# A change to a kernel

A Trainium2 kernel in raw Bass. Each change is traced through the code before it is run; then its result is given, and at the end why.

## The inputs

From the reference program:

~~~python
kernel_name = 'mk_conv_seq_d2_conv_nhwc768_r2_0c302d'
_drawn_inputs = setup_inputs
def setup_inputs(seed: int=0):
    np.random.seed(seed)
    _w = jnp.asarray
    def _rec_inputs():
        import jax
        import jax.numpy as jnp
        _gk = jax.random.key(seed)
        x = -2.692e-05 + 0.9999 * jax.random.normal(jax.random.fold_in(_gk, 1), (4, 45, 90, 384), jnp.float32)
        return x
    x = _rec_inputs()
    def _L0_conv_setup():
        import jax, jax.numpy as jnp
        import numpy as np
        NUM_BLOCKS = 8
        BLOCK = 48
        FACTOR = 1
        LAM = 0.01
        FRAC = 1.0
        SCALE = 0.02
        def _softshrink(v, lam):
            return jnp.where(v > lam, v - lam, jnp.where(v < -lam, v + lam, 0.0))
        key = jax.random.key(seed)
        k1, k2, k3, k4, k5 = jax.random.split(key, 5)
        B, H, W, C = (4, 45, 90, 384)
        x = jax.random.normal(k1, (B, H, W, C), jnp.float32)
        w1 = SCALE * jax.random.normal(k2, (2, NUM_BLOCKS, BLOCK, BLOCK * FACTOR), jnp.float32)
        b1 = SCALE * jax.random.normal(k3, (2, NUM_BLOCKS, BLOCK * FACTOR), jnp.float32)
        w2 = SCALE * jax.random.normal(k4, (2, NUM_BLOCKS, BLOCK * FACTOR, BLOCK), jnp.float32)
        b2 = SCALE * jax.random.normal(k5, (2, NUM_BLOCKS, BLOCK), jnp.float32)
        return {'x': x, 'w1': w1, 'b1': b1, 'w2': w2, 'b2': b2}
    _L0_conv_all = _L0_conv_setup()
    _L0_conv_in = {k: v for k, v in _L0_conv_all.items() if k in ('w1', 'b1', 'w2', 'b2')}
    del _L0_conv_all
    def _L1_conv_setup():
        import jax, jax.numpy as jnp
        import numpy as np
        NUM_BLOCKS = 8
        SPARSITY = 0.01
        HARD_FRAC = 1.0
        HSF = 1
        SCALE = 0.02
        def _softshrink(v, lam):
            return jnp.sign(v) * jnp.maximum(jnp.abs(v) - lam, 0.0)
        key = jax.random.key(seed)
        ks = jax.random.split(key, 5)
        B, H, W, C = (4, 45, 90, 384)
        nb, bs = (NUM_BLOCKS, C // NUM_BLOCKS)
        x = jax.random.normal(ks[0], (B, H, W, C), jnp.float32)
        w1 = SCALE * jax.random.normal(ks[1], (2, nb, bs, bs * HSF), jnp.float32)
        b1 = SCALE * jax.random.normal(ks[2], (2, nb, bs * HSF), jnp.float32)
        w2 = SCALE * jax.random.normal(ks[3], (2, nb, bs * HSF, bs), jnp.float32)
        b2 = SCALE * jax.random.normal(ks[4], (2, nb, bs), jnp.float32)
        return {'x': x, 'w1': w1, 'b1': b1, 'w2': w2, 'b2': b2}
    _L1_conv_all = _L1_conv_setup()
    _L1_conv_in = {k: v for k, v in _L1_conv_all.items() if k in ('w1', 'b1', 'w2', 'b2')}
    del _L1_conv_all
    return {'x': x, 'L0_conv_w1': _L0_conv_in['w1'], 'L0_conv_b1': _L0_conv_in['b1'], 'L0_conv_w2': _L0_conv_in['w2'], 'L0_conv_b2': _L0_conv_in['b2'], 'L1_conv_w1': _L1_conv_in['w1'], 'L1_conv_b1': _L1_conv_in['b1'], 'L1_conv_w2': _L1_conv_in['w2'], 'L1_conv_b2': _L1_conv_in['b2']}
def setup_inputs(seed=0):
    import zlib
    import numpy as np
    out = dict(_drawn_inputs(seed))
    spreads = {}
    factors = {'L0_conv_w1': 8.0,
     'L0_conv_b1': 8.0,
     'L0_conv_w2': 8.0,
     'L0_conv_b2': 8.0,
     'L1_conv_w1': 4.64,
     'L1_conv_b1': 8.0,
     'L1_conv_w2': 3.845,
     'L1_conv_b2': 3.753}
    for name, (base, spread) in spreads.items():
        noise = np.random.default_rng([zlib.crc32(name.encode()), seed]).standard_normal(out[name].shape)
        drawn = base * np.exp(spread * noise) if base else spread * noise
        out[name] = jnp.asarray(drawn.astype(out[name].dtype))
    for name, factor in factors.items():
        out[name] = (out[name] * factor).astype(out[name].dtype)
    return out
~~~

## The kernel

This version passes the check below. Parts that the changes do not touch are left out, as marked.

~~~python
from contextlib import ExitStack
import numpy as np
import concourse.bass as bass
from concourse import mybir
F32 = mybir.dt.float32
F32R = mybir.dt.float32r
ALU = mybir.AluOpType
ACT = mybir.ActivationFunctionType
B, H, W, C = 4, 45, 90, 384
KW = (H // 2 + 1)
KWP = KW + 1
BS = 48
NBLK = C // BS
LAM = 0.01
HH = H // 2 + 1
T2 = 64
PR = T2 + H
SUBS = 2
ITERS = B // SUBS
STEPK = 4
STEPS = KWP // STEPK
NM = STEPK * H
HP = (H + 1) // 2
FCH = 2
NFC = -(-HP // FCH)
XCH = 9
NXC = H // XCH
def constants():
    w, kw = np.arange(W), np.arange(KWP)
    h, kh = np.arange(H), np.arange(H)
    norm = 1 / np.sqrt(H * W)
    live = (kw < KW)
    parts = {}
    def put(name, rows):
        full = np.zeros((128, rows.shape[1]))
        full[: rows.shape[0]] = rows
        parts[name] = full
    aw = 2 * np.pi * np.outer(w, kw) / W
    put("w_fwd", np.concatenate([np.cos(aw) * live, np.sin(aw) * live], 1))
    ah = 2 * np.pi * np.outer(h, kh) / H
    co, si = np.cos(ah) * norm, np.sin(ah) * norm
    pair = lambda a, b: np.stack([a, b], 1).reshape(2 * H, H)
    put("h_cas", pair(co + si, co - si))
    put("h_re", pair(co, -si))
    put("h_im", pair(-si, -co))
    ci, sn = -np.cos(ah.T) * norm, -np.sin(ah.T) * norm
    real = np.concatenate([ci[:, :HH], sn[:, :HH]], 1)
    up = np.zeros((PR, 2 * HH))
    up[T2:] = real
    put("u0_lo", real)
    put("u0_hi", up)
    both = np.zeros((PR, 2 * H))
    both[:H] = np.concatenate([ci, sn], 1)
    both[T2:] = np.concatenate([-sn, ci], 1)
    put("u1", both)
    for name, weight, sign in (("w_pos", live * 1.0, -1), ("w_neg", live * 1.0, 1), ("w_one", live * np.where(kw == 0, 1.0, 2.0), -1)):
        rows = np.stack([np.cos(aw.T) * weight[:, None], sign * np.sin(aw.T) * weight[:, None]], 1).reshape(2 * KWP, W)
        put(name, np.concatenate([rows, rows], 0))
    put("ident", np.eye(128))
    sign = np.ones((128, 1))
    sign[BS:2 * BS] = -1
    put("sign", sign)
    at, where = 0, {}
    for name, a in parts.items():
        where[name] = (at, a.shape[1])
        at += a.shape[1]
    return np.concatenate(list(parts.values()), 1).astype(np.float32), where
class Ring:
    def __init__(self, slots, uses):
        self.uses, self.total, self.count = uses, [0] * slots, {}
        for phase, (n, adds) in uses.items():
            for c, add in enumerate(adds):
                self.total[c % n] += add
                self.count[phase, c] = self.total[c % n]
    def slot(self, phase, c):
        return c % self.uses[phase][0]
    def landed(self, it, phase, c):
        return it * self.total[self.slot(phase, c)] + self.count[phase, c]
    def vacant(self, it, phase, c):
        before = self.count[phase, c] - self.uses[phase][1][c]
        return it * self.total[self.slot(phase, c)] + before if before else None
    def ended(self, it, phase):
        n, adds = self.uses[phase]
        last = {c % n: c for c in range(len(adds))}
        return [(k, self.landed(it, phase, c)) for k, c in last.items()]
def schedule():
    order = []
    def groups(kind, l, s):
        n = 4 if kind == "fwd" else 2
        return [(kind, l, s, tuple(range(j, min(j + n, HP)))) for j in range(0, HP, n)]
    def plain(gs):
        for g in gs:
            half[0] ^= 1
            order.append(g + (half[0],))
    half = [1]
    def middle(l, s, light, start, late=(), g0=None, j0=None):
        light = list(light)
        def gap(i, h):
            if (i, -h) >= start and light:
                order.append(light.pop(0) + (h,))
        for i in range(STEPS):
            order.append(("a", l, s, i))
            if i == 0 and j0:
                order.append(("j0",) + j0)
            gap(i, 1)
            order.append(("b", l, s, i))
            if i:
                order.append(("d", l, s, i - 1))
            order.append(("c", l, s, i))
            if i:
                order.append(("t", l, s, i - 1))
            gap(i, 0)
            if i:
                order.append(("e", l, s, i - 1))
        half[0] = 0
        plain(light + list(late))
        if g0:
            order.append(("g0",) + g0)
        order.extend((k, l, s, STEPS - 1) for k in "dte")
    plain(groups("fwd", 0, 0))
    order.append(("g0", 0, 0))
    middle(0, 0, groups("fwd", 0, 1), (0, -1), g0=(0, 1))
    middle(0, 1, groups("inv", 0, 0), (1, -1), groups("fwd", 1, 0), g0=(1, 0), j0=(0, 0))
    middle(1, 0, groups("inv", 0, 1), (0, 0), groups("fwd", 1, 1), g0=(1, 1), j0=(0, 1))
    middle(1, 1, groups("inv", 1, 0), (0, 0), j0=(1, 0))
# ... lines 126 to 128 left out
def spectral_layers(nc, x, l0_w1, l0_b1, l0_w2, l0_b2, l1_w1, l1_b1, l1_w2, l1_b2, const, out, where):
    ctx = ExitStack()
    with ctx:
        sb = lambda name, shape, dt=F32: ctx.enter_context(nc.sbuf_tensor(name, shape, dt))
        sem = lambda name: ctx.enter_context(nc.semaphore(name))
        scr_f = [nc.dram_tensor(f"scr_f{s}", (H, 2 * KWP, C), F32, kind="Internal").ap() for s in range(SUBS)]
        scr_i = [[nc.dram_tensor(f"scr_i{l}{s}", (2, 2 * KWP, (HH, H)[l], C), F32, kind="Internal").ap()
                  for s in range(SUBS)] for l in range(2)]
        img = [sb(f"img{s}", [128, H, C]) for s in range(SUBS)]
        cst = sb("cst", [128, const.shape[1]])
        K = {n: cst[:, a:a + m] for n, (a, m) in where.items()}
        iw_hi = {n: sb(f"{n}_hi", [128, W], F32R) for n in ("w_pos", "w_neg", "w_one")}
        iw_lo = {n: sb(f"{n}_lo", [128, W], F32R) for n in ("w_pos", "w_neg", "w_one")}
        w1 = [sb("w1_0", [2 * BS + 1, NBLK // 2, 2 * BS]), sb("w1_1", [2 * BS + 1, NBLK, 2 * BS])]
        w2 = [sb("w2_0", [2 * BS + 1, NBLK // 2, 2 * BS]), sb("w2_1", [2 * BS + 1, NBLK, 2 * BS])]
        fring = sb("fring", [128, 2, FCH, C])
        jring = sb("jring", [128, 2, 2, C], F32R)
        with nc.sbuf_tensor("grow", [128, STEPK, C], F32) as grow, nc.sbuf_tensor("z", [128, 2, 2 * C], F32) as z:
            pass
        jmore = sb("jmore", [128, 4, 2, C], F32R)
        zf = z[:, :, :].rearrange("p k (j c) -> p k j c", c=C)
        fslots = [fring[:, 0], fring[:, 1], zf[:, 0], zf[:, 1]]
        jslots = [jring[:, 0], jring[:, 1]] + [jmore[:, k] for k in range(4)]
        xt = sb("xt", [2 * BS + 1, NBLK, NM])
        o1 = sb("o1", [2 * BS + 1, NBLK, NM])
        clip = sb("clip", [112, 2, 2 * NM])
        ss = sb("ss", [112, 4, STEPK * 2, T2])
        spec = sb("spec", [128, STEPK, C])
        et = sb("et", [128, 2, 2, C], F32R)
        ps = ctx.enter_context(nc.psum_tensor("ps", [128, 8, 512], F32))
        c_ld, w_ld, w_ok = sem("const_loaded"), sem("weights_loaded"), sem("weights_ready")
        img_clr = [sem(f"img{s}_cleared") for s in range(SUBS)]
        grow_clr, jmore_clr = sem("grow_cleared"), sem("jmore_cleared")
        ps_clr, wfix = sem("psum_cleared"), sem("weights_cleared")
        x_ld = [[sem(f"x{s}_{k}_loaded") for k in range(NXC)] for s in range(SUBS)]
        x_first = [sem(f"x_first_{k}_loaded") for k in range(NXC)]
        y_st = [[sem(f"y{s}_{k}_stored") for k in range(NXC)] for s in range(SUBS)]
        fw_mm, fw_copy = sem("fw_product"), sem("fw_copied")
        f_st = [sem(f"f_slot{k}_stored") for k in range(4)]
        mid = []
        for l in range(2):
            m = {n: sem(f"l{l}_{n}") for n in ("a_mm", "b_mm", "c_mm", "d_mm", "t_mm", "e_mm", "a_act", "a_dve",
                                               "b_act", "b_dve", "c_act", "c_dve", "d_clip", "d_ss", "t_act", "t_dve",
                                               "e_hi", "e_lo", "g_ld")}
            m["e_st"] = [sem(f"l{l}_e_slot{k}_stored") for k in range(2)]
            mid.append(m)
        j_ld = [sem(f"j_slot{k}_loaded") for k in range(6)]
        iw_mm, iw_add = sem("iw_product"), sem("iw_added")
        f_adds = [32] * (NFC - 1) + [16]
        f_ring = Ring(4, {(0, 0): (4, f_adds), (0, 1): (2, f_adds), (1, 0): (4, f_adds), (1, 1): (4, f_adds)})
        JC = (-(-HH // 2), HP)
        j_ring = Ring(6, {(0, 0): (2, [16] * JC[0]), (0, 1): (2, [16] * JC[0]),
                          (1, 0): (2, [16] * JC[1]), (1, 1): (6, [16] * JC[1])})
        jobs_of = lambda l, c: min(2 * c + 2, HP) if l == 0 else c + 1
        order = schedule()
        def fw_count(it, l, s):
            return (it * 2 + l) * SUBS + s
        def mid_count(it, s, i):
            return (it * SUBS + s) * STEPS + i
        def inv_rows(l, j):
            if l == 0:
                return [j, H - j] if j else [0]
            return [2 * j, 2 * j + 1][: H - 2 * j]
        def dve_copy(dst, src):
            return nc.vector.tensor_copy(dst, src)
        def dve_relu(dst, src):
            return nc.vector.tensor_scalar(dst, src, 0.0, None, ALU.max)
        def dve_mid(dve, l, s, it):
            m, nb = mid[l], (2, 4)[l]
            def d_ss(n):
                for q in range(nb):
                    dve.wait_ge(m["d_clip"], n * nb + q + 1)
                    rows = (2 * BS, T2 + BS)[l]
                    for r in range(2):
                        part = slice(r * NM, (r + 1) * NM)
                        dst = ss[0:rows, 2 * q + r, 0:STEPK, 0:H] if l == 0 else ss[0:rows, q, r:2 * STEPK:2, 0:H]
                        last = nc.vector.scalar_tensor_tensor(
                            out=dst, in0=clip[0:rows, q, part].rearrange("p (k m) -> p k m", m=H), scalar=2 * LAM,
                            in1=ps[0:rows, 4 + q, part].rearrange("p (k m) -> p k m", m=H), op0=ALU.min, op1=ALU.subtract)
                    last.then_inc(m["d_ss"], 1)
            def e_lo(n):
                for q in range(nb):
                    dve.wait_ge(m["e_hi"], n * nb + q + 1)
                    rows = (T2 + 2 * HH, 2 * H)[l]
                    nc.vector.tensor_tensor(et[0:rows, q % 2, 1, :], ps[0:rows, 4 + q, 0:C],
                                            et[0:rows, q % 2, 0, :].bitcast(F32), ALU.subtract).then_inc(m["e_lo"], 1)
            def first(i):
                n = mid_count(it, s, i)
                for q in range(1, nb, 2):
                    a_copy(dve, dve_copy, l, n, q, "a_dve")
                for q in range(1, nb, 2):
                    b_copy(dve, dve_copy, l, n, q, "b_dve")
                for q in range(1, nb, 2):
                    c_relu(dve, dve_relu, l, n, q, "c_dve")
            def rest(i):
                n = mid_count(it, s, i)
                d_ss(n)
                for q in range(1, nb, 2):
                    t_copy(dve, dve_copy, l, n, q, "t_dve")
                e_lo(n)
            def both(i, second):
                n, o = mid_count(it, s, i), mid_count(it, s, i - 1)
                for q in range(1, nb, 2):
                    a_copy(dve, dve_copy, l, n, q, "a_dve")
                d_ss(o)
                for q in range(1, nb, 2):
                    b_copy(dve, dve_copy, l, n, q, "b_dve")
                for q in range(1, nb, 2):
                    t_copy(dve, dve_copy, l, o, q, "t_dve")
                for q in range(1, nb, 2):
                    c_relu(dve, dve_relu, l, n, q, "c_dve")
                e_lo(o)
            skewed(dve, first, rest, both)
        def copy_fwd(eng, it, l, s, j, half):
            ph, c = fw_count(it, l, s), j // FCH
            rows = T2 + 2 * KWP if 2 * j + 1 < H else 2 * KWP
            if f_ring.vacant(it, (l, s), c) is not None:
                eng.wait_ge(f_st[f_ring.slot((l, s), c)], f_ring.vacant(it, (l, s), c))
            eng.wait_ge(fw_mm, ph * HP + j + 1)
            dst, src = fslots[f_ring.slot((l, s), c)][0:rows, j % FCH, :], ps[0:rows, 4 * half + j % 4, 0:C]
            nc.scalar.activation(dst, src, ACT.Copy).then_inc(fw_copy, 1)
        def load_x(eng, b, s, k, loaded):
            eng.dma_start(img[s][0:W, k * XCH:(k + 1) * XCH, :],
                          x[b, k * XCH:(k + 1) * XCH].rearrange("h w c -> w h c")).then_inc(loaded, 16)
        def a_copy(eng, copy, l, n, q, done):
            nb = (2, 4)[l]
            eng.wait_ge(mid[l]["a_mm"], n * nb + q + 1)
            if l == 0:
                dst, src = z[0:PR, q, 0:C], ps[0:PR, q, 0:C]
            else:
                dst = z[0:PR, q // 2, :].rearrange("p (b r c) -> p b r c", r=2, c=BS)[:, :, q % 2, :]
                src = ps[0:PR, q, 0:C].rearrange("p (b c) -> p b c", c=BS)
            copy(dst, src).then_inc(mid[l][done], 1)
        def b_copy(eng, copy, l, n, q, done):
            nb = (2, 4)[l]
            eng.wait_ge(mid[l]["b_mm"], n * nb + q + 1)
            pair, b0, bank = (q, 0, 2 + q) if l == 0 else (q // 2, 4 * (q % 2), q)
            dst = xt[0:2 * BS, b0:b0 + 4, pair * 2 * H:(pair + 1) * 2 * H].rearrange("p b (k m) -> p b k m", k=2)
            src = ps[0:2 * BS, bank, :].rearrange("p (b k m) -> p b k m", b=4, k=2)[:, :, :, 0:H]
            copy(dst, src).then_inc(mid[l][done], 1)
        def c_relu(eng, relu, l, n, q, done):
            nb = (2, 4)[l]
            eng.wait_ge(mid[l]["c_mm"], n * nb + q + 1)
            dst = o1[0:2 * BS, 2 * q:2 * q + 2, :].rearrange("p b n -> p (b n)")
            relu(dst, ps[0:2 * BS, q, 0:2 * NM]).then_inc(mid[l][done], 1)
        def t_copy(eng, copy, l, n, q, done):
            nb = (2, 4)[l]
            eng.wait_ge(mid[l]["t_mm"], n * nb + q + 1)
            if l == 0:
                dst, src = spec[0:PR, q, :], ps[0:PR, 6 + q, 0:C]
            else:
                dst = spec[0:PR, q, :].rearrange("p (b c) -> p b c", c=BS)
                src = ps[0:PR, 4 + q, :].rearrange("p (b c) -> p b c", c=T2)[:, :, 0:BS]
            copy(dst, src).then_inc(mid[l][done], 1)
        def act_copy(dst, src):
            return nc.scalar.activation(dst, src, ACT.Copy)
        def act_relu(dst, src):
            return nc.scalar.activation(dst, src, ACT.Relu)
        def stage_copies(eng, kind, copy, relu, l, n, parity):
            name = "act" if parity == 0 else "dve"
            for q in range(parity, (2, 4)[l], 2):
                if kind == "a":
                    a_copy(eng, copy, l, n, q, "a_" + name)
                elif kind == "b":
                    b_copy(eng, copy, l, n, q, "b_" + name)
                elif kind == "c":
                    c_relu(eng, relu, l, n, q, "c_" + name)
                elif kind == "t":
                    t_copy(eng, copy, l, n, q, "t_" + name)
        block = ctx.enter_context(nc.Block())
        @block.sync
        def _(sp):
            def load_g(it, l, s, i):
                rows = scr_f[s].rearrange("h (e k) c -> (h e) k c", e=2)
                sp.dma_start(grow[0:2 * H, :, :], rows[:, i * STEPK:(i + 1) * STEPK, :]).then_inc(mid[l]["g_ld"], 16)
            def load_j(it, l, s, c):
                rows = scr_i[l][s].rearrange("e q h c -> (e q) h c")
                h0, h1 = 2 * c, min(2 * c + 2, (HH, H)[l])
                k = j_ring.slot((l, s), c)
                sp.dma_start(jslots[k][0:4 * KWP, 0:h1 - h0, :].bitcast(F32), rows[:, h0:h1, :]).then_inc(j_ld[k], 16)
            for k in range(NXC):
                sp.wait_ge(img_clr[0], k + 1)
                load_x(sp, 0, 0, k, x_first[k])
            for it in range(ITERS):
                for kind, l, s, *what in order:
                    m, nb, ph = mid[l], (2, 4)[l], fw_count(it, l, s)
                    if kind == "g0":
                        for k, n in f_ring.ended(it, (l, s)):
                            sp.wait_ge(f_st[k], n)
                        if (l, s) == (0, 1):
                            sp.wait_ge(m["a_mm"], (mid_count(it, 0, 0) + STEPS) * nb)
                        sp.wait_ge(grow_clr, it + 1)
                        load_g(it, l, s, 0)
                    if kind == "a" and what[0] + 1 < STEPS:
                        sp.wait_ge(m["a_mm"], (mid_count(it, s, what[0]) + 1) * nb)
                        load_g(it, l, s, what[0] + 1)
                    if kind == "e":
                        i = what[0]
                        for q in range(nb):
                            sp.wait_ge(m["e_lo"], mid_count(it, s, i) * nb + q + 1)
                            if l == 0:
                                for t in range(2):
                                    kk = STEPK * i + 2 * q + t
                                    dst = scr_i[0][s][:, 2 * kk:2 * kk + 2].rearrange("e u h c -> (u h) e c")
                                    sp.dma_start(dst, et[t * T2:t * T2 + 2 * HH, q % 2, :, :].bitcast(F32)).then_inc(m["e_st"][q % 2], 16)
                            else:
                                kk = STEPK * i + q
                                dst = scr_i[1][s][:, 2 * kk:2 * kk + 2].rearrange("e u h c -> (u h) e c")
                                sp.dma_start(dst, et[0:2 * H, q % 2, :, :].bitcast(F32)).then_inc(m["e_st"][q % 2], 16)
                    if kind == "fwd":
                        jobs = what[0]
                        for c in range(jobs[0] // FCH, jobs[-1] // FCH + 1):
                            j0, j1 = c * FCH, min((c + 1) * FCH, HP)
                            sp.wait_ge(fw_copy, ph * HP + j1)
                            k = f_ring.slot((l, s), c)
                            for t in range(2):
                                n = len(range(2 * j0 + t, min(2 * j1, H), 2))
                                if n:
                                    dst = scr_f[s][2 * j0 + t:2 * j0 + t + 2 * n - 1:2].rearrange("h q c -> q h c")
                                    sp.dma_start(dst, fslots[k][t * T2:t * T2 + 2 * KWP, 0:n, :]).then_inc(f_st[k], 16)
                    if kind == "j0":
                        for k in range(2):
                            sp.wait_ge(m["e_st"][k], (mid_count(it, s, 0) + STEPS) * 32)
                        if (l, s) != (0, 0):
                            sp.wait_ge(iw_mm, ph * HP)
                        for c in range(j_ring.uses[l, s][0]):
                            load_j(it, l, s, c)
                    if kind == "inv":
                        R, jobs = j_ring.uses[l, s][0], what[0]
                        for c in range(R, JC[l]):
                            if jobs[0] < jobs_of(l, c - R) <= jobs[-1] + 1:
                                sp.wait_ge(iw_mm, ph * HP + jobs_of(l, c - R))
                                load_j(it, l, s, c)
        @block.gpsimd
        def _(pool):
            clears = [(img[0][T2:128, k * XCH:(k + 1) * XCH, :], 0.0, img_clr[0]) for k in range(3)]
            clears += [(t[:, :, :], 0.0, wfix) for t in (w1[0], w1[1], w2[0], w2[1])]
            clears += [(ss[:, :, :, :], 0.0, wfix), (xt[2 * BS:2 * BS + 1, :, :], 1.0, wfix), (o1[2 * BS:2 * BS + 1, :, :], 1.0, wfix),
                       (jring[4 * KWP:128, :, :, :].bitcast(F32), 0.0, wfix)]
            clears += [(img[1][T2:128, k * XCH:(k + 1) * XCH, :], 0.0, img_clr[1]) for k in range(NXC)]
            done = {}
            for t, v, which in clears:
                done[which.name] = done.get(which.name, 0) + 1
                nc.gpsimd.memset(t, v).then_inc(which, 1)
                pool.wait_ge(which, done[which.name])
            pool.wait_ge(c_ld, 16)
            for n in iw_hi:
                nc.gpsimd.tensor_copy(iw_hi[n][:, :], K[n]).then_inc(w_ok, 1)
            pool.wait_ge(w_ok, 3)
            for n in iw_hi:
                nc.gpsimd.tensor_tensor(iw_lo[n][:, :], K[n], iw_hi[n][:, :].bitcast(F32), ALU.subtract).then_inc(w_ok, 1)
            pool.wait_ge(w_ld, 16 * 18)
            for t in (w1[1], w2[1]):
                v = t[0:2 * BS, :, 0:BS]
                nc.gpsimd.tensor_scalar(v, v, K["sign"][0:2 * BS, :], None, ALU.mult).then_inc(w_ok, 1)
            for n, t in enumerate(w2):
                pool.wait_ge(w_ok, 8 + n)
                v = t[2 * BS:2 * BS + 1, :, :]
                nc.gpsimd.tensor_scalar(v, v, LAM, None, ALU.add).then_inc(w_ok, 1)
            for k in range(NXC):
                load_x(pool, 1, 1, k, x_ld[1][k])
            for it in range(ITERS):
                for s in range(SUBS):
                    ph = fw_count(it, 1, s)
                    for k in range(NXC + 1):
                        if k < NXC:
                            pool.wait_ge(iw_add, ph * HP + min(-(-(k + 1) * XCH // 2), HP))
                            pool.dma_start(out[it * SUBS + s, k * XCH:(k + 1) * XCH].rearrange("h w c -> w h c"),
                                           img[s][0:W, k * XCH:(k + 1) * XCH, :]).then_inc(y_st[s][k], 16)
                        if k > 0 and it + 1 < ITERS:
                            pool.wait_ge(y_st[s][k - 1], 16 * (it + 1))
                            load_x(pool, (it + 1) * SUBS + s, s, k - 1, x_ld[s][k - 1])
            for s in range(SUBS):
                for k in range(NXC):
                    pool.wait_ge(y_st[s][k], 16 * ITERS)
        @block.scalar
        def _(act):
            act.dma_start(cst[:, :], const).then_inc(c_ld, 16)
            act.wait_ge(wfix, 4)
            n = 2 * BS
            for t, a, b in ((w1[0], l0_w1, l0_b1), (w2[0], l0_w2, l0_b2)):
                for j in range(2):
                    act.dma_start(t[j * BS:(j + 1) * BS, :, j * BS:(j + 1) * BS],
                                  a[0, j::2].rearrange("n i o -> i n o")).then_inc(w_ld, 16)
                act.dma_start(t[n:n + 1, :, :], b[0:1].rearrange("a (q j) o -> a q (j o)", j=2)).then_inc(w_ld, 16)
            for t, a, b in ((w1[1], l1_w1, l1_b1), (w2[1], l1_w2, l1_b2)):
                for i in range(2):
                    for o in range(2):
                        act.dma_start(t[i * BS:(i + 1) * BS, :, o * BS:(o + 1) * BS],
                                      a[i ^ o].rearrange("n i o -> i n o")).then_inc(w_ld, 16)
                for o in range(2):
                    act.dma_start(t[n:n + 1, :, o * BS:(o + 1) * BS], b[o:o + 1]).then_inc(w_ld, 16)
            act.wait_ge(ps_clr, 1)
            for it in range(ITERS):
                for kind, l, s, *what in order:
                    m, nb = mid[l], (2, 4)[l]
                    if kind == "fwd":
                        for j in what[0]:
                            copy_fwd(act, it, l, s, j, what[1])
                    if kind in ("a", "b", "c", "t"):
                        stage_copies(act, kind, act_copy, act_relu, l, mid_count(it, s, what[0]), 0)
                    if kind == "d":
                        n, rows = mid_count(it, s, what[0]), (2 * BS, T2 + BS)[l]
                        for q in range(nb):
                            if q >= 2:
                                act.wait_ge(m["d_ss"], n * nb + q - 1)
                            act.wait_ge(m["d_mm"], n * nb + q + 1)
                            act_relu(clip[0:rows, q % 2, :], ps[0:rows, 4 + q, 0:2 * NM]).then_inc(m["d_clip"], 1)
                    if kind == "e":
                        n, rows = mid_count(it, s, what[0]), (T2 + 2 * HH, 2 * H)[l]
                        for q in range(nb):
                            act.wait_ge(m["e_mm"], n * nb + q + 1)
                            if (s, what[0]) != (0, 0) or q >= 2:
                                act.wait_ge(m["e_st"][q % 2], 32 * n + 16 * (q // 2))
                            act_copy(et[0:rows, q % 2, 0, :], ps[0:rows, 4 + q, 0:C]).then_inc(m["e_hi"], 1)
        @block.vector
        def _(dve):
            nc.vector.memset(ps[:, :, :], 0.0).then_inc(ps_clr, 1)
            dve.wait_ge(img_clr[0], 3)
            for k in range(3, NXC):
                nc.vector.memset(img[0][T2:128, k * XCH:(k + 1) * XCH, :], 0.0).then_inc(img_clr[0], 1)
            for it in range(ITERS):
                nc.vector.memset(grow[T2:128, :, :], 0.0).then_inc(grow_clr, 1)
                for kind, l, s, *what in order:
                    m, nb, ph = mid[l], (2, 4)[l], fw_count(it, l, s)
                    if (kind, l, s) == ("j0", 1, 1):
                        dve.wait_ge(m["e_mm"], (mid_count(it, s, 0) + STEPS) * nb)
                        nc.vector.memset(jmore[4 * KWP:128, :, :, :].bitcast(F32), 0.0).then_inc(jmore_clr, 1)
                    if kind in ("a", "b", "c", "t"):
                        stage_copies(dve, kind, dve_copy, dve_relu, l, mid_count(it, s, what[0]), 1)
                    if kind == "d":
                        n, rows = mid_count(it, s, what[0]), (2 * BS, T2 + BS)[l]
                        for q in range(nb):
                            dve.wait_ge(m["d_clip"], n * nb + q + 1)
                            for r in range(2):
                                part = slice(r * NM, (r + 1) * NM)
                                dst = ss[0:rows, 2 * q + r, 0:STEPK, 0:H] if l == 0 else ss[0:rows, q, r:2 * STEPK:2, 0:H]
                                last = nc.vector.scalar_tensor_tensor(
                                    out=dst, in0=clip[0:rows, q % 2, part].rearrange("p (k m) -> p k m", m=H), scalar=2 * LAM,
                                    in1=ps[0:rows, 4 + q, part].rearrange("p (k m) -> p k m", m=H), op0=ALU.min, op1=ALU.subtract)
                            last.then_inc(m["d_ss"], 1)
                    if kind == "e":
                        n, rows = mid_count(it, s, what[0]), (T2 + 2 * HH, 2 * H)[l]
                        for q in range(nb):
                            dve.wait_ge(m["e_hi"], n * nb + q + 1)
                            nc.vector.tensor_tensor(et[0:rows, q % 2, 1, :], ps[0:rows, 4 + q, 0:C],
                                                    et[0:rows, q % 2, 0, :].bitcast(F32), ALU.subtract).then_inc(m["e_lo"], 1)
                    if kind == "inv":
                        for j in what[0]:
                            dve.wait_ge(iw_mm, ph * HP + j + 1)
                            hs = inv_rows(l, j)
                            bank = 4 * what[1] + 2 * (j % 2)
                            if len(hs) == 1:
                                y, p = img[s][0:W, hs[0], :], ps[0:W, bank, 0:C]
                            else:
                                y, p = img[s][0:W, hs[0]:hs[1] + 1:hs[1] - hs[0], :], ps[0:W, bank:bank + 2, 0:C]
                            nc.vector.tensor_tensor(y, p, y, ALU.add).then_inc(iw_add, 1)
        @block.tensor
        def _(pe):
            mm = nc.tensor.matmul
            pe.wait_ge(c_ld, 16)
            pe.wait_ge(ps_clr, 1)
            tenant = [None, None]
            def vacate(half):
                for sem_, n in tenant[half] or []:
                    pe.wait_ge(sem_, n)
            def fwd(l, s, it, jobs, half):
                ph = fw_count(it, l, s)
                vacate(half)
                for j in jobs:
                    for k in range(NXC):
                        if l == 0 and 2 * j <= k * XCH < 2 * j + 2:
                            if (it, s) == (0, 0):
                                pe.wait_ge(x_first[k], 16)
                            else:
                                pe.wait_ge(x_ld[s][k], 16 * (it + s))
                    if l == 1 and j == 0:
                        pe.wait_ge(iw_add, (ph - 1) * HP)
                    for t in range(2):
                        h = 2 * j + t
                        if h < H:
                            last = mm(ps[t * T2:t * T2 + 2 * KWP, 4 * half + j % 4, 0:C], K["w_fwd"], img[s][:, h, :], start=True, stop=True)
                    last.then_inc(fw_mm, 1)
                tenant[half] = [(fw_copy, ph * HP + jobs[-1] + 1)]
            def inv(l, s, it, jobs, half):
                ph = fw_count(it, l, s)
                vacate(half)
                if (l, s) == (1, 1):
                    pe.wait_ge(jmore_clr, it + 1)
                for j in jobs:
                    c, at = (j // 2, j % 2) if l == 0 else (j, 0)
                    k = j_ring.slot((l, s), c)
                    if at == 0:
                        pe.wait_ge(j_ld[k], j_ring.landed(it, (l, s), c))
                    for t, _h in enumerate(inv_rows(l, j)):
                        n = ("w_pos", "w_neg")[t] if l == 0 else "w_one"
                        bank, row = 4 * half + 2 * (j % 2) + t, jslots[k][:, at if l == 0 else t, :]
                        mm(ps[0:W, bank, 0:C], iw_hi[n][:, :], row, start=True, stop=False)
                        last = mm(ps[0:W, bank, 0:C], iw_lo[n][:, :], row, start=False, stop=True)
                    last.then_inc(iw_mm, 1)
                tenant[half] = [(iw_add, ph * HP + jobs[-1] + 1)]
            def stage(kind, l, s, it, i):
                m, nb = mid[l], (2, 4)[l]
                half = nb // 2
                def a_h(n):
                    pe.wait_ge(m["g_ld"], 16 * (n + 1))
                    vacate(0)
                    for q in range(nb):
                        pair, name = (q, "h_cas") if l == 0 else (q // 2, ("h_re", "h_im")[q % 2])
                        for t in range(2):
                            last = mm(ps[t * T2:t * T2 + H, q, 0:C], K[name], grow[:, 2 * pair + t, :], start=True, stop=True)
                        last.then_inc(m["a_mm"], 1)
                def b_transpose(n):
                    for q in range(nb):
                        pair, b0, bank = (q, 0, 2 + q) if l == 0 else (q // 2, 4 * (q % 2), q)
                        if l == 0:
                            pe.wait_ge(m[("a_act", "a_dve")[q]], n + 1)
                        elif q % 2 == 0:
                            pe.wait_ge(m["a_act"], n * 2 + pair + 1)
                            pe.wait_ge(m["a_dve"], n * 2 + pair + 1)
                        for b in range(4):
                            last = nc.tensor.transpose(ps[0:2 * BS, bank, b * 128:b * 128 + PR],
                                                       z[0:PR, pair, (b0 + b) * 2 * BS:(b0 + b + 1) * 2 * BS], K["ident"][0:PR, 0:PR])
                        last.then_inc(m["b_mm"], 1)
                def c_block(n):
                    pe.wait_ge(m["b_act"], (n + 1) * half)
                    pe.wait_ge(m["b_dve"], (n + 1) * half)
                    for q in range(nb):
                        for b in range(2):
                            last = mm(ps[0:2 * BS, q, b * NM:(b + 1) * NM], w1[l][:, 2 * q + b, :], xt[:, 2 * q + b, :], start=True, stop=True)
                        last.then_inc(m["c_mm"], 1)
                    tenant[0] = [(m["c_act"], (n + 1) * half), (m["c_dve"], (n + 1) * half)]
# ... lines 561 to 573 left out
                def t_transpose(n):
                    pe.wait_ge(m["d_ss"], (n + 1) * nb)
                    for q in range(nb):
                        rows, wide, bank = (2 * BS, 2 * BS, 6 + q) if l == 0 else (T2 + BS, 128, 4 + q)
                        for b in range(4):
                            modes = ss[0:rows, b, 2 * q:2 * q + 2, :].rearrange("p k m -> p (k m)")[:, 0:PR]
                            last = nc.tensor.transpose(ps[0:PR, bank, b * wide:b * wide + rows], modes, K["ident"][0:rows, 0:rows])
                        last.then_inc(m["t_mm"], 1)
# ... lines 582 to 607 left out
def kernel(**inputs):
# ... lines 609 to 611 left out
    const, where = constants()
# ... lines 613 to 617 left out
    for name, a in arrays.items():
        args.append(nc.dram_tensor(name, a.shape, mybir.dt.from_np(a.dtype), kind="ExternalInput").ap())
    out = nc.dram_tensor("y", (B, H, W, C), F32, kind="ExternalOutput").ap()
# ... lines 621 to 624 left out
~~~

## The check

Each version is built for the chip and then run in the instruction-level simulator with its race detector on. The run must end, and the outputs must be finite and agree with the reference within bounds. A version can fail by a data race, a semaphore race, a deadlock, NaN or inf, wrong values, a read of memory that it has not written, or a refusal by the build. The simulator fills memory that was never written with NaN and refuses most reads of bytes that still belong to an earlier tile.

## Change 1, to the kernel above

~~~diff
--- before.py
+++ after.py
@@ -23,8 +23,9 @@
 HP = (H + 1) // 2
 FCH = 2
 NFC = -(-HP // FCH)
-XCH = 9
+XCH = 5
 NXC = H // XCH
+POOL_CLEARS = 6
 def constants():
     w, kw = np.arange(W), np.arange(KWP)
     h, kh = np.arange(H), np.arange(H)
@@ -119,7 +120,7 @@
         order.extend((k, l, s, STEPS - 1) for k in "dte")
     plain(groups("fwd", 0, 0))
     order.append(("g0", 0, 0))
-    middle(0, 0, groups("fwd", 0, 1), (0, -1), g0=(0, 1))
+    middle(0, 0, [], (0, 0), groups("fwd", 0, 1), g0=(0, 1))
     middle(0, 1, groups("inv", 0, 0), (1, -1), groups("fwd", 1, 0), g0=(1, 0), j0=(0, 0))
     middle(1, 0, groups("inv", 0, 1), (0, 0), groups("fwd", 1, 1), g0=(1, 1), j0=(0, 1))
     middle(1, 1, groups("inv", 1, 0), (0, 0), j0=(1, 0))
@@ -141,27 +142,25 @@
         iw_lo = {n: sb(f"{n}_lo", [128, W], F32R) for n in ("w_pos", "w_neg", "w_one")}
         w1 = [sb("w1_0", [2 * BS + 1, NBLK // 2, 2 * BS]), sb("w1_1", [2 * BS + 1, NBLK, 2 * BS])]
         w2 = [sb("w2_0", [2 * BS + 1, NBLK // 2, 2 * BS]), sb("w2_1", [2 * BS + 1, NBLK, 2 * BS])]
-        fring = sb("fring", [128, 2, FCH, C])
         jring = sb("jring", [128, 2, 2, C], F32R)
         with nc.sbuf_tensor("grow", [128, STEPK, C], F32) as grow, nc.sbuf_tensor("z", [128, 2, 2 * C], F32) as z:
             pass
         jmore = sb("jmore", [128, 4, 2, C], F32R)
-        zf = z[:, :, :].rearrange("p k (j c) -> p k j c", c=C)
-        fslots = [fring[:, 0], fring[:, 1], zf[:, 0], zf[:, 1]]
+        fslots = [z[:, k, :].rearrange("p (j c) -> p j c", c=C) for k in range(2)] + [grow[:, 2 * k:2 * k + 2, :] for k in range(2)]
         jslots = [jring[:, 0], jring[:, 1]] + [jmore[:, k] for k in range(4)]
         xt = sb("xt", [2 * BS + 1, NBLK, NM])
         o1 = sb("o1", [2 * BS + 1, NBLK, NM])
         clip = sb("clip", [112, 2, 2 * NM])
         ss = sb("ss", [112, 4, STEPK * 2, T2])
         spec = sb("spec", [128, STEPK, C])
-        et = sb("et", [128, 2, 2, C], F32R)
+        et = sb("et", [128, 4, 2, C], F32R)
         ps = ctx.enter_context(nc.psum_tensor("ps", [128, 8, 512], F32))
         c_ld, w_ld, w_ok = sem("const_loaded"), sem("weights_loaded"), sem("weights_ready")
         img_clr = [sem(f"img{s}_cleared") for s in range(SUBS)]
         grow_clr, jmore_clr = sem("grow_cleared"), sem("jmore_cleared")
+        late_clr = sem("img0_rest_cleared")
         ps_clr, wfix = sem("psum_cleared"), sem("weights_cleared")
         x_ld = [[sem(f"x{s}_{k}_loaded") for k in range(NXC)] for s in range(SUBS)]
-        x_first = [sem(f"x_first_{k}_loaded") for k in range(NXC)]
         y_st = [[sem(f"y{s}_{k}_stored") for k in range(NXC)] for s in range(SUBS)]
         fw_mm, fw_copy = sem("fw_product"), sem("fw_copied")
         f_st = [sem(f"f_slot{k}_stored") for k in range(4)]
@@ -170,12 +169,12 @@
             m = {n: sem(f"l{l}_{n}") for n in ("a_mm", "b_mm", "c_mm", "d_mm", "t_mm", "e_mm", "a_act", "a_dve",
                                                "b_act", "b_dve", "c_act", "c_dve", "d_clip", "d_ss", "t_act", "t_dve",
                                                "e_hi", "e_lo", "g_ld")}
-            m["e_st"] = [sem(f"l{l}_e_slot{k}_stored") for k in range(2)]
+            m["e_st"] = [sem(f"l{l}_e_slot{k}_stored") for k in range((2, 4)[l])]
             mid.append(m)
         j_ld = [sem(f"j_slot{k}_loaded") for k in range(6)]
         iw_mm, iw_add = sem("iw_product"), sem("iw_added")
         f_adds = [32] * (NFC - 1) + [16]
-        f_ring = Ring(4, {(0, 0): (4, f_adds), (0, 1): (2, f_adds), (1, 0): (4, f_adds), (1, 1): (4, f_adds)})
+        f_ring = Ring(4, {(l, s): (4, f_adds) for l in range(2) for s in range(SUBS)})
         JC = (-(-HH // 2), HP)
         j_ring = Ring(6, {(0, 0): (2, [16] * JC[0]), (0, 1): (2, [16] * JC[0]),
                           (1, 0): (2, [16] * JC[1]), (1, 1): (6, [16] * JC[1])})
@@ -210,8 +209,8 @@
                 for q in range(nb):
                     dve.wait_ge(m["e_hi"], n * nb + q + 1)
                     rows = (T2 + 2 * HH, 2 * H)[l]
-                    nc.vector.tensor_tensor(et[0:rows, q % 2, 1, :], ps[0:rows, 4 + q, 0:C],
-                                            et[0:rows, q % 2, 0, :].bitcast(F32), ALU.subtract).then_inc(m["e_lo"], 1)
+                    nc.vector.tensor_tensor(et[0:rows, q, 1, :], ps[0:rows, 4 + q, 0:C],
+                                            et[0:rows, q, 0, :].bitcast(F32), ALU.subtract).then_inc(m["e_lo"], 1)
             def first(i):
                 n = mid_count(it, s, i)
                 for q in range(1, nb, 2):
@@ -306,9 +305,7 @@
                 h0, h1 = 2 * c, min(2 * c + 2, (HH, H)[l])
                 k = j_ring.slot((l, s), c)
                 sp.dma_start(jslots[k][0:4 * KWP, 0:h1 - h0, :].bitcast(F32), rows[:, h0:h1, :]).then_inc(j_ld[k], 16)
-            for k in range(NXC):
-                sp.wait_ge(img_clr[0], k + 1)
-                load_x(sp, 0, 0, k, x_first[k])
+            sp.dma_start(cst[:, :], const).then_inc(c_ld, 16)
             for it in range(ITERS):
                 for kind, l, s, *what in order:
                     m, nb, ph = mid[l], (2, 4)[l], fw_count(it, l, s)
@@ -330,11 +327,11 @@
                                 for t in range(2):
                                     kk = STEPK * i + 2 * q + t
                                     dst = scr_i[0][s][:, 2 * kk:2 * kk + 2].rearrange("e u h c -> (u h) e c")
-                                    sp.dma_start(dst, et[t * T2:t * T2 + 2 * HH, q % 2, :, :].bitcast(F32)).then_inc(m["e_st"][q % 2], 16)
+                                    sp.dma_start(dst, et[t * T2:t * T2 + 2 * HH, q, :, :].bitcast(F32)).then_inc(m["e_st"][q], 16)
                             else:
                                 kk = STEPK * i + q
                                 dst = scr_i[1][s][:, 2 * kk:2 * kk + 2].rearrange("e u h c -> (u h) e c")
-                                sp.dma_start(dst, et[0:2 * H, q % 2, :, :].bitcast(F32)).then_inc(m["e_st"][q % 2], 16)
+                                sp.dma_start(dst, et[0:2 * H, q, :, :].bitcast(F32)).then_inc(m["e_st"][q], 16)
                     if kind == "fwd":
                         jobs = what[0]
                         for c in range(jobs[0] // FCH, jobs[-1] // FCH + 1):
@@ -347,8 +344,8 @@
                                     dst = scr_f[s][2 * j0 + t:2 * j0 + t + 2 * n - 1:2].rearrange("h q c -> q h c")
                                     sp.dma_start(dst, fslots[k][t * T2:t * T2 + 2 * KWP, 0:n, :]).then_inc(f_st[k], 16)
                     if kind == "j0":
-                        for k in range(2):
-                            sp.wait_ge(m["e_st"][k], (mid_count(it, s, 0) + STEPS) * 32)
+                        for e_st in m["e_st"]:
+                            sp.wait_ge(e_st, (mid_count(it, s, 0) + STEPS) * (32, 16)[l])
                         if (l, s) != (0, 0):
                             sp.wait_ge(iw_mm, ph * HP)
                         for c in range(j_ring.uses[l, s][0]):
@@ -359,9 +356,23 @@
                             if jobs[0] < jobs_of(l, c - R) <= jobs[-1] + 1:
                                 sp.wait_ge(iw_mm, ph * HP + jobs_of(l, c - R))
                                 load_j(it, l, s, c)
+        def load_weights(pool):
+            n = 2 * BS
+            for t, a, b in ((w1[0], l0_w1, l0_b1), (w2[0], l0_w2, l0_b2)):
+                for j in range(2):
+                    pool.dma_start(t[j * BS:(j + 1) * BS, :, j * BS:(j + 1) * BS],
+                                  a[0, j::2].rearrange("n i o -> i n o")).then_inc(w_ld, 16)
+                pool.dma_start(t[n:n + 1, :, :], b[0:1].rearrange("a (q j) o -> a q (j o)", j=2)).then_inc(w_ld, 16)
+            for t, a, b in ((w1[1], l1_w1, l1_b1), (w2[1], l1_w2, l1_b2)):
+                for i in range(2):
+                    for o in range(2):
+                        pool.dma_start(t[i * BS:(i + 1) * BS, :, o * BS:(o + 1) * BS],
+                                      a[i ^ o].rearrange("n i o -> i n o")).then_inc(w_ld, 16)
+                for o in range(2):
+                    pool.dma_start(t[n:n + 1, :, o * BS:(o + 1) * BS], b[o:o + 1]).then_inc(w_ld, 16)
         @block.gpsimd
         def _(pool):
-            clears = [(img[0][T2:128, k * XCH:(k + 1) * XCH, :], 0.0, img_clr[0]) for k in range(3)]
+            clears = [(img[0][T2:128, k * XCH:(k + 1) * XCH, :], 0.0, img_clr[0]) for k in range(POOL_CLEARS)]
             clears += [(t[:, :, :], 0.0, wfix) for t in (w1[0], w1[1], w2[0], w2[1])]
             clears += [(ss[:, :, :, :], 0.0, wfix), (xt[2 * BS:2 * BS + 1, :, :], 1.0, wfix), (o1[2 * BS:2 * BS + 1, :, :], 1.0, wfix),
                        (jring[4 * KWP:128, :, :, :].bitcast(F32), 0.0, wfix)]
@@ -371,6 +382,16 @@
                 done[which.name] = done.get(which.name, 0) + 1
                 nc.gpsimd.memset(t, v).then_inc(which, 1)
                 pool.wait_ge(which, done[which.name])
+                if which is img_clr[0]:
+                    load_x(pool, 0, 0, done[which.name] - 1, x_ld[0][done[which.name] - 1])
+                    if done[which.name] == POOL_CLEARS:
+                        for k in range(POOL_CLEARS, NXC):
+                            pool.wait_ge(late_clr, k - POOL_CLEARS + 1)
+                            load_x(pool, 0, 0, k, x_ld[0][k])
+                if t is clears[POOL_CLEARS + 3][0]:
+                    load_weights(pool)
+            for k in range(NXC):
+                load_x(pool, 1, 1, k, x_ld[1][k])
             pool.wait_ge(c_ld, 16)
             for n in iw_hi:
                 nc.gpsimd.tensor_copy(iw_hi[n][:, :], K[n]).then_inc(w_ok, 1)
@@ -385,8 +406,6 @@
                 pool.wait_ge(w_ok, 8 + n)
                 v = t[2 * BS:2 * BS + 1, :, :]
                 nc.gpsimd.tensor_scalar(v, v, LAM, None, ALU.add).then_inc(w_ok, 1)
-            for k in range(NXC):
-                load_x(pool, 1, 1, k, x_ld[1][k])
             for it in range(ITERS):
                 for s in range(SUBS):
                     ph = fw_count(it, 1, s)
@@ -403,21 +422,6 @@
                     pool.wait_ge(y_st[s][k], 16 * ITERS)
         @block.scalar
         def _(act):
-            act.dma_start(cst[:, :], const).then_inc(c_ld, 16)
-            act.wait_ge(wfix, 4)
-            n = 2 * BS
-            for t, a, b in ((w1[0], l0_w1, l0_b1), (w2[0], l0_w2, l0_b2)):
-                for j in range(2):
-                    act.dma_start(t[j * BS:(j + 1) * BS, :, j * BS:(j + 1) * BS],
-                                  a[0, j::2].rearrange("n i o -> i n o")).then_inc(w_ld, 16)
-                act.dma_start(t[n:n + 1, :, :], b[0:1].rearrange("a (q j) o -> a q (j o)", j=2)).then_inc(w_ld, 16)
-            for t, a, b in ((w1[1], l1_w1, l1_b1), (w2[1], l1_w2, l1_b2)):
-                for i in range(2):
-                    for o in range(2):
-                        act.dma_start(t[i * BS:(i + 1) * BS, :, o * BS:(o + 1) * BS],
-                                      a[i ^ o].rearrange("n i o -> i n o")).then_inc(w_ld, 16)
-                for o in range(2):
-                    act.dma_start(t[n:n + 1, :, o * BS:(o + 1) * BS], b[o:o + 1]).then_inc(w_ld, 16)
             act.wait_ge(ps_clr, 1)
             for it in range(ITERS):
                 for kind, l, s, *what in order:
@@ -438,15 +442,14 @@
                         n, rows = mid_count(it, s, what[0]), (T2 + 2 * HH, 2 * H)[l]
                         for q in range(nb):
                             act.wait_ge(m["e_mm"], n * nb + q + 1)
-                            if (s, what[0]) != (0, 0) or q >= 2:
-                                act.wait_ge(m["e_st"][q % 2], 32 * n + 16 * (q // 2))
-                            act_copy(et[0:rows, q % 2, 0, :], ps[0:rows, 4 + q, 0:C]).then_inc(m["e_hi"], 1)
+                            if n > 0:
+                                act.wait_ge(m["e_st"][q], (32, 16)[l] * n)
+                            act_copy(et[0:rows, q, 0, :], ps[0:rows, 4 + q, 0:C]).then_inc(m["e_hi"], 1)
         @block.vector
         def _(dve):
             nc.vector.memset(ps[:, :, :], 0.0).then_inc(ps_clr, 1)
-            dve.wait_ge(img_clr[0], 3)
-            for k in range(3, NXC):
-                nc.vector.memset(img[0][T2:128, k * XCH:(k + 1) * XCH, :], 0.0).then_inc(img_clr[0], 1)
+            for k in range(POOL_CLEARS, NXC):
+                nc.vector.memset(img[0][T2:128, k * XCH:(k + 1) * XCH, :], 0.0).then_inc(late_clr, 1)
             for it in range(ITERS):
                 nc.vector.memset(grow[T2:128, :, :], 0.0).then_inc(grow_clr, 1)
                 for kind, l, s, *what in order:
@@ -471,8 +474,8 @@
                         n, rows = mid_count(it, s, what[0]), (T2 + 2 * HH, 2 * H)[l]
                         for q in range(nb):
                             dve.wait_ge(m["e_hi"], n * nb + q + 1)
-                            nc.vector.tensor_tensor(et[0:rows, q % 2, 1, :], ps[0:rows, 4 + q, 0:C],
-                                                    et[0:rows, q % 2, 0, :].bitcast(F32), ALU.subtract).then_inc(m["e_lo"], 1)
+                            nc.vector.tensor_tensor(et[0:rows, q, 1, :], ps[0:rows, 4 + q, 0:C],
+                                                    et[0:rows, q, 0, :].bitcast(F32), ALU.subtract).then_inc(m["e_lo"], 1)
                     if kind == "inv":
                         for j in what[0]:
                             dve.wait_ge(iw_mm, ph * HP + j + 1)
@@ -498,10 +501,7 @@
                 for j in jobs:
                     for k in range(NXC):
                         if l == 0 and 2 * j <= k * XCH < 2 * j + 2:
-                            if (it, s) == (0, 0):
-                                pe.wait_ge(x_first[k], 16)
-                            else:
-                                pe.wait_ge(x_ld[s][k], 16 * (it + s))
+                            pe.wait_ge(x_ld[s][k], 16 * (it + 1))
                     if l == 1 and j == 0:
                         pe.wait_ge(iw_add, (ph - 1) * HP)
                     for t in range(2):
~~~

### Trace

**Step 1. Hunks in order.**
- Constants: `XCH` 9→5, so `NXC` is 9; `POOL_CLEARS = 6` is new.
- Schedule: the `fwd` groups for (0,1) move from between stages of `middle(0, 0, ...)` to its `late` list.
- Buffers: `fring` is gone. `fslots` are now two views of `z` and two of `grow`. `et` grows to four slots.
- Semaphores: `late_clr` added, `x_first` removed, `e_st` is 2 or 4 per layer.
- `f_ring`: four slots for every phase.
- Vector, scalar and sync code: `et` indexed by `q`; `e_st` counts changed.
- Sync: loads `cst`; no longer loads x.
- GpSimd: loads x for image 0 after each clear, loads the weights, and loads image 1 earlier.
- Scalar: weight and constant loads removed.
- Vector: clears chunks 6 to 8 of `img[0]`, incrementing `late_clr`.
- Tensor: one wait on `x_ld[s][k]`.

**Step 2. Space and chunk shapes.** `fring` held 2·2·384·4 = 6144 bytes per partition, and `et` gains 2·2·384·4 = 6144. The total is unchanged. 45 / 5 = 9 chunks cover every row of H. The PE wait fires where `2 * j <= k * XCH < 2 * j + 2`: row 0 at j=0, row 5 at j=2, row 10 at j=5, row 40 at j=20. Each chunk's first row falls inside exactly one job, so every chunk is awaited before its first use.

**Step 3. Are the x loads ordered after the clears?** Pool clears chunk k, waits on `img_clr[0]`, then issues the load. For k = 6, 7, 8 it waits on `late_clr` at 1, 2, 3, which Vector increments in that order with no prior wait. The counts hold: the first load of `x_ld[0][k]` gives 16, and iteration 1's load, issued after the store, gives 32; the wait is `16 * (it + 1)`. Image 1 likewise. No cycle appears, because Vector's late clears depend on nothing.

**Step 4. Weights.** `clears[POOL_CLEARS + 3]` is index 9; indices 6 to 9 are `w1[0], w1[1], w2[0], w2[1]`. So `load_weights` runs after the fourth weight clear has been awaited. The 3+3+6+6 = 18 DMAs agree with `pool.wait_ge(w_ld, 16 * 18)`. `c_ld` still gets one increment of 16. These close.

**Step 5. `et` and `e_st`.** In layer 0, q is 0 or 1 and each slot gets two DMAs, 32 per step. In layer 1 q runs 0 to 3 with one DMA each, 16 per step. Scalar waits for `(32, 16)[l] * n` before reusing slot q: n=0 skips, n=1 waits 32 or 16, the last step waits for all preceding ones. The `j0` wait uses the same factors. Every wait requires the whole count issued so far on that slot, so no partial count can satisfy it early.

**Step 6. `f_ring` totals.** NFC = ceil(23 / 2) = 12, so each slot takes three chunks: slots 0 to 2 get 96 and slot 3 gets 32+32+16 = 80 per phase. `vacant` for (0,0), c=0..3, iteration 0 is None: count minus add is 0. At c=4 slot 0 requires 32. These counts fit the DMAs issued: two per chunk, one for chunk 11.

**Step 7. `grow` as a forward slot during the middle stages.** Can `copy_fwd` for (0,1) overwrite `grow` while `a_h` still reads it? The (0,1) groups now come after every `a`, `b` and `c` of (0,0). Scalar waits on `fw_mm` from a later PE matmul; the Trainium skill states for TensorE that matmuls start and complete in program order, so the earlier reads have finished. `load_g` at `g0` waits `f_ring.ended` on all four slots. Refilling `z` by `a_copy` follows `a_mm`, which follows `g_ld`, which follows those waits. Closed.

**Step 8. `grow` against its own clear.** Vector executes `nc.vector.memset(grow[T2:128, :, :], 0.0).then_inc(grow_clr, 1)` at the start of each iteration. In the old code `grow` was next written only by `load_g`, after `sp.wait_ge(grow_clr, it + 1)`. Now Scalar also writes it. For (0,0), c=2, j=4: slot 2, `fslots[2]` is `grow[:, 0:2, :]`, and `rows = T2 + 2 * KWP` = 64 + 48 = 112. So the destination is `grow[0:112, 0, :]`, overlapping the memset on partitions 64 to 111. Who orders the two?

**Step 9. Scalar's waits in iteration 0.** Scalar first waits `ps_clr` ≥ 1. That is the earlier Vector instruction, not the `grow` memset. At j=4 `vacant` is None, so no `f_st` wait. Then `fw_mm` ≥ 5. PE reaches that product after `c_ld`, `ps_clr`, and `x_ld[0][0]`, `x_ld[0][1]` at 16 (row 5 is the last chunk start among rows 0 to 9). `vacate(1)` finds no tenant. Pool issues loads 0 and 1 after its own clears; the `late_clr` waits come only after load 5. None of these involves the `grow` memset, which sits behind three `img[0]` memsets on Vector. Even the strongest available link, `late_clr`, would precede it in program order.

`grow_clr` is awaited only by `sp` at `g0`, after all of `fwd` (0,0). Therefore the two writes of `grow[64:112]` have no order. If the memset lands second, it would zero half of the copied rows (the odd h), or of what the store reads.

**Step 10. Later chunks and iteration 1.** Slot 3 (j=6, 7) has the same exposure. In iteration 1 the memset follows Vector's last add of iteration 0, while PE's forward groups wait at most on `iw_add`, which precedes the memset. So the gap repeats there, as far as the printed lines show; the end of `schedule` is left out.

**Step 11. Contents of rows 90 to 127 of `grow` in `a_h`.** The constants are zero there, and stale copies are finite, so these products vanish. No fault arises. The partly left-out `d_block`, `e_h`, `inv` and `stage` lines do not enter the path above.

**Step 12. Weighing.** The chunk counts, weights and `et` rings hold. The finding is two writers of `grow` on different engines, Vector's clear and Scalar's forward copy, with no semaphore between them. The lack of an order holds on every schedule, so the race detector should object in the first forward phase. Wrong values would be only a possible result of bad timing. The forecast is a data race.

Verdict before the run: it fails with a data race (chance of passing: 5 in 100).

### Result

The version failed with a data race.

~~~text
RaceCondition: Single-core race (core 0)
WRITE(grow) without proper synchronization with prior op WRITE(grow) which is DVE instruction #5, but this WRITE is only synchronized with DVE instructions through #1.
Prior Instruction I-3196 : DVE Memset out=[dt.float32@grow_set+98304:[[1536, 64], [1, 1536]]] mode=Const constant=0  update:S[grow_cleared]++1
Current Instruction I-1325 : ACT Activation wait:S[fw_product]>=5 out=[dt.float32@grow_set:[[1536, 112], [1, 384]]] in=[dt.float32@ps_set+2048:[[4096, 112], [1, 384]], 0, 1, 0] func=ActivationFunctionType.Copy  update:S[fw_copied]++1
~~~

## Trying a fix

Steps 8 to 10 found it: DVE instruction #5 is the `grow_cleared` memset on 64 partitions, while the 112-partition ACT copy waits only for `fw_product` at 5 and is synchronized through DVE #1. Scalar needs a wait on `grow_clr` in each iteration.

~~~diff
--- before.py
+++ after.py
@@ -425,4 +425,5 @@
             act.wait_ge(ps_clr, 1)
             for it in range(ITERS):
+                act.wait_ge(grow_clr, it + 1)
                 for kind, l, s, *what in order:
                     m, nb = mid[l], (2, 4)[l]
~~~

Scalar now starts each iteration's copies after that iteration's clear of `grow`. Iteration 0's clear depends on no other engine, and iteration 1's follows adds whose Scalar work is already finished, so no cycle arises. Later reuse of `grow` is ordered through `fw_mm`, `f_st` and `g_ld`. The remaining risk is another fault in the new x loads, the moved forward groups or the `et` reuse between layers, partly behind left-out lines. A pass is likely. Chance of passing: 87 in 100.

The patched version passed the check.

The patched version passed, which confirms that the missing wait was the fault met; it was not run on a chip. `act.wait_ge(grow_clr, it + 1)` cures it by a real order. It stands before all of Scalar's work in an iteration, so the copies into the two `z` slots, `j = 0` to 3, also wait: that overlap with the clear is given up. No part of the change is lost. Iteration 1's wait was not tested alone.

## Why change 1 failed

The rule is from the Trainium skill's architecture page: engines run independently, and unsynchronized access to the same memory is a real hazard. Before the change the forward slots were `fring` and `z`, so the next write to `grow` after its clear was that of `load_g`, which `sp.wait_ge(grow_clr, it + 1)` protected. On a chip a late clear could zero copied odd rows before their store; not run.

The trace in hindsight. The forecast of a data race was right. Steps 8 and 9 decided the case and hold: step 8 found the two writers and their shared partitions, and step 9 showed that Scalar's one Vector link is `ps_clr`. The message's source offset 2048 counts elements, 4 banks of 512, which agrees with `vacate(1)` and half 1. Recounted: 12 chunks give 96, 96, 96 and 80 per phase, 18 weight loads, 9 x chunks, and 6144 bytes removed and added.

Step 10, on iteration 1, rested partly on the left-out end of `schedule`. No run shows that gap by itself, though the added wait uses `it + 1` and covers it too. The patched version keeps the x-load, weight, `et` and ring changes, and its pass agrees with steps 3 to 7 closing.

To carry over. When a buffer is reused as a slot for a new writer engine, list every earlier read and write of the bytes it will write, one-time or per-iteration clears included, and check that each is complete before the new write, by a wait of the new writer or through a chain of waits; a wait that another queue holds protects only that queue's later instructions and what is ordered after them.
